# A change to a kernel

A Trainium2 kernel in Tile for eight cores. Each change is traced through the code before it is run; then its result is given, and at the end why.

## The reference

~~~python
import numpy as np
import jax
import jax.numpy as jnp
def _softmax(x, axis=-1):
    return jax.nn.softmax(x, axis=axis)
def _gelu(x):
    return jax.nn.gelu(x, approximate=True)
def _silu(x):
    return jax.nn.silu(x)
def _sigmoid(x):
    return jax.nn.sigmoid(x)
def _layernorm(x, axis=-1, eps=1e-05):
    m = jnp.mean(x, axis=axis, keepdims=True)
    v = jnp.var(x, axis=axis, keepdims=True)
    return (x - m) / jnp.sqrt(v + eps)
def _scatter_add(tgt, idx, src, axis=0):
    return tgt.at[idx].add(src)
def _segment_sum(src, seg, n):
    return jax.ops.segment_sum(src, seg, n)
kernel_name = 'mk_xattn_seq_d1_seqx_r4_30b351'
def setup_float32(seed: int=0):
    np.random.seed(seed)
    _w = jnp.asarray
    def _rec_inputs():
        import jax
        import jax.numpy as jnp
        _rk = jax.random.key(0)
        x = -0.0001233 + 1 * jax.random.normal(jax.random.fold_in(_rk, 1), (128, 128, 320), jnp.float32)
        _lenS = 128 - jax.random.randint(jax.random.fold_in(_rk, 7), (128,), 0, max(1, 128 // 4) + 1, jnp.int32)
        _lenS2 = 128 - jax.random.randint(jax.random.fold_in(_rk, 8), (128,), 0, max(1, 128 // 4) + 1, jnp.int32)
        _ctx_2048P = jax.random.normal(jax.random.fold_in(_rk, 11), (128, 16, 512), jnp.float32)
        _ctx_2048c = jax.random.dirichlet(jax.random.fold_in(_rk, 511), 0.3 * jnp.ones((16,), jnp.float32), (128, 128))
        _ctx_2048t = jnp.einsum('bsk,bkd->bsd', _ctx_2048c, _ctx_2048P)
        _ctx_2048t = _ctx_2048t * jax.lax.rsqrt(jnp.mean(jnp.square(_ctx_2048t)) + 1e-12) * 0.953939
        ctx_2048 = 0.00266749 + 0.998873 * (_ctx_2048t + 0.3 * jax.random.normal(jax.random.fold_in(_rk, 611), (128, 128, 512), jnp.float32))
        return (x, ctx_2048)
    x, ctx_2048 = _rec_inputs()
    def _L0_xattn_setup():
        import jax, jax.numpy as jnp
        import numpy as np
        B, S, C = (2, 1024, 320)
        CA = 512
        HEADS = 20
        HD = C // HEADS
        N_TXT, N_OBJ, N_OTH, N_IP = (77, 4, 4, 16)
        SCALE_OBJ = SCALE_OTH = SCALE_IP = 1.0
        RESCALE = 1.0
        def _heads(x):
            b, l, _ = x.shape
            return x.reshape(b, l, HEADS, HD).transpose(0, 2, 1, 3)
        def _merge(x):
            b, h, l, d = x.shape
            return x.transpose(0, 2, 1, 3).reshape(b, l, h * d)
        def _sdpa(q, k, v):
            scale = 1.0 / np.sqrt(HD).astype(np.float32)
            s = jnp.einsum('bhqd,bhkd->bhqk', q, k) * scale
            p = jax.nn.softmax(s, axis=-1)
            return jnp.einsum('bhqk,bhkd->bhqd', p, v)
        key = jax.random.key(0)
        ks = jax.random.split(key, 16)
        g = lambda k, shp, fan: jax.random.normal(k, shp, jnp.float32) / np.sqrt(fan).astype(np.float32)
        return {'hidden_states': jax.random.normal(ks[0], (B, S, C), jnp.float32), 'encoder_hidden_states': jax.random.normal(ks[1], (B, N_TXT + N_OBJ + N_OTH + N_IP, CA), jnp.float32), 'to_q_w': g(ks[2], (C, C), C), 'to_k_w': g(ks[3], (CA, C), CA), 'to_v_w': g(ks[4], (CA, C), CA), 'to_k_object_w': g(ks[5], (CA, C), CA), 'to_v_object_w': g(ks[6], (CA, C), CA), 'to_k_others_w': g(ks[7], (CA, C), CA), 'to_v_others_w': g(ks[8], (CA, C), CA), 'to_k_ip_w': g(ks[9], (CA, C), CA), 'to_v_ip_w': g(ks[10], (CA, C), CA), 'to_out_w': g(ks[11], (C, C), C), 'to_out_b': jnp.zeros((C,), jnp.float32)}
    _L0_xattn_all = _L0_xattn_setup()
    _L0_xattn_in = {k: v for k, v in _L0_xattn_all.items() if k in ('to_q_w', 'to_k_w', 'to_v_w', 'to_k_object_w', 'to_v_object_w', 'to_k_others_w', 'to_v_others_w', 'to_k_ip_w', 'to_v_ip_w', 'to_out_w', 'to_out_b')}
    del _L0_xattn_all
    return {'x': x, 'ctx_2048': ctx_2048, 'L0_xattn_to_q_w': _L0_xattn_in['to_q_w'], 'L0_xattn_to_k_w': _L0_xattn_in['to_k_w'], 'L0_xattn_to_v_w': _L0_xattn_in['to_v_w'], 'L0_xattn_to_k_object_w': _L0_xattn_in['to_k_object_w'], 'L0_xattn_to_v_object_w': _L0_xattn_in['to_v_object_w'], 'L0_xattn_to_k_others_w': _L0_xattn_in['to_k_others_w'], 'L0_xattn_to_v_others_w': _L0_xattn_in['to_v_others_w'], 'L0_xattn_to_k_ip_w': _L0_xattn_in['to_k_ip_w'], 'L0_xattn_to_v_ip_w': _L0_xattn_in['to_v_ip_w'], 'L0_xattn_to_out_w': _L0_xattn_in['to_out_w'], 'L0_xattn_to_out_b': _L0_xattn_in['to_out_b']}
def reference_float32(x, ctx_2048, L0_xattn_to_q_w, L0_xattn_to_k_w, L0_xattn_to_v_w, L0_xattn_to_k_object_w, L0_xattn_to_v_object_w, L0_xattn_to_k_others_w, L0_xattn_to_v_others_w, L0_xattn_to_k_ip_w, L0_xattn_to_v_ip_w, L0_xattn_to_out_w, L0_xattn_to_out_b):
    import jax
    import jax.numpy as jnp
    def _L0_xattn_ref(hidden_states, encoder_hidden_states, to_q_w, to_k_w, to_v_w, to_k_object_w, to_v_object_w, to_k_others_w, to_v_others_w, to_k_ip_w, to_v_ip_w, to_out_w, to_out_b):
        import jax, jax.numpy as jnp
        import numpy as np
        B, S, C = (2, 1024, 320)
        CA = 512
        HEADS = 20
        HD = C // HEADS
        N_TXT, N_OBJ, N_OTH, N_IP = (77, 4, 4, 16)
        SCALE_OBJ = SCALE_OTH = SCALE_IP = 1.0
        RESCALE = 1.0
        def _heads(x):
            b, l, _ = x.shape
            return x.reshape(b, l, HEADS, HD).transpose(0, 2, 1, 3)
        def _merge(x):
            b, h, l, d = x.shape
            return x.transpose(0, 2, 1, 3).reshape(b, l, h * d)
        def _sdpa(q, k, v):
            scale = 1.0 / np.sqrt(HD).astype(np.float32)
            s = jnp.einsum('bhqd,bhkd->bhqk', q, k) * scale
            p = jax.nn.softmax(s, axis=-1)
            return jnp.einsum('bhqk,bhkd->bhqd', p, v)
        residual = hidden_states
        end = N_TXT
        ehs_txt = encoder_hidden_states[:, :end]
        ehs_obj = encoder_hidden_states[:, end:end + N_OBJ]
        ehs_oth = encoder_hidden_states[:, end + N_OBJ:end + N_OBJ + N_OTH]
        ehs_ip = encoder_hidden_states[:, end + N_OBJ + N_OTH:]
        q = _heads(hidden_states @ to_q_w)
        h_txt = _sdpa(q, _heads(ehs_txt @ to_k_w), _heads(ehs_txt @ to_v_w))
        h_obj = _sdpa(q, _heads(ehs_obj @ to_k_object_w), _heads(ehs_obj @ to_v_object_w))
        h_oth = _sdpa(q, _heads(ehs_oth @ to_k_others_w), _heads(ehs_oth @ to_v_others_w))
        h_ip = _sdpa(q, _heads(ehs_ip @ to_k_ip_w), _heads(ehs_ip @ to_v_ip_w))
        out = _merge(h_txt) + SCALE_OBJ * _merge(h_obj) + SCALE_OTH * _merge(h_oth) + SCALE_IP * _merge(h_ip)
        out = out @ to_out_w + to_out_b
        out = (out + residual) / RESCALE
        return out
    x = _L0_xattn_ref(x, ctx_2048, L0_xattn_to_q_w, L0_xattn_to_k_w, L0_xattn_to_v_w, L0_xattn_to_k_object_w, L0_xattn_to_v_object_w, L0_xattn_to_k_others_w, L0_xattn_to_v_others_w, L0_xattn_to_k_ip_w, L0_xattn_to_v_ip_w, L0_xattn_to_out_w, L0_xattn_to_out_b)
    return x
_drawn_inputs = setup_float32
def setup_float32(seed=0):
    import zlib
    import numpy as np
    out = dict(_drawn_inputs(seed))
    spreads = {'L0_xattn_to_out_b': (0.0, 0.1)}
    factors = {}
    for name, (base, spread) in spreads.items():
        noise = np.random.default_rng([zlib.crc32(name.encode()), seed]).standard_normal(out[name].shape)
        drawn = base * np.exp(spread * noise) if base else spread * noise
        out[name] = jnp.asarray(drawn.astype(out[name].dtype))
    for name, factor in factors.items():
        out[name] = (out[name] * factor).astype(out[name].dtype)
    return out
def setup_inputs():
    return {k: jnp.asarray(v).astype(jnp.bfloat16) for k, v in setup_float32(0).items()}
def reference(**inputs):
    out = reference_float32(**{k: v.astype(jnp.float32) for k, v in inputs.items()})
    return jax.tree.map(lambda v: v.astype(jnp.bfloat16), out)
~~~

## The kernel

This version passes the check below.

~~~python
import contextlib
import itertools
from concourse import mybir, bass
from concourse.libnrt import get_dma_mask_from_physical, logical_to_physical_core_id, PhysicalAddress
from concourse.masks import make_identity
P = 128
BF = mybir.dt.bfloat16
F32 = mybir.dt.float32
AF = mybir.ActivationFunctionType
ALU = mybir.AluOpType
AX = mybir.AxisListType
NB, S, C, CA, H, D = 16, 128, 320, 512, 20, 16
SEGS = [(0, 0, 77, 0), (3, 85, 128, 77)]
NK = 120
PFX = "L0_xattn_to_"
WK = ["k_w", "k_object_w", "k_others_w", "k_ip_w"]
WV = ["v_w", "v_object_w", "v_others_w", "v_ip_w"]
NCHUNK = 8
PER = NB // NCHUNK
NLAND = 4
SEND = 17
BIG = 2.0 ** 90
PE_SUM, PE_RES = 6, 7
SPLIT = 5
TR, OP, LATE = 13, 15, 8
PTB = (3, 3, 3)
MANUAL = {mybir.EngineType.SP, mybir.EngineType.Pool}
def input_shard_spec():
    return {}
def kernel(tc, ins, outs):
    nc = tc.nc
    x, ctx = ins["x"], ins["ctx_2048"]
    out = outs[0]
    ov = out.rearrange("b q c -> q b c")
    w = {k[len(PFX):]: v for k, v in ins.items() if k.startswith(PFX)}
    NG = NB // 4
    keep = contextlib.ExitStack()
    const = keep.enter_context(tc.sbuf_pool(name="const", bufs=1))
    ps = keep.enter_context(tc.psum_pool(name="ps", bufs=2))
    with (
        keep,
        contextlib.ExitStack() as fast,
    ):
        big = fast.enter_context(tc.sbuf_pool(name="big", bufs=1))
        work = fast.enter_context(tc.sbuf_pool(name="work", bufs=2))
        wq = const.tile([P, 6, C], BF, name="wq")
        wkv = [const.tile([P, 4, 2 * C], BF, name=f"wkv{s}") for s in range(4)]
        wo = const.tile([P, 3, C], BF, name="wo")
        bias = const.tile([P, C], BF, name="bias")
        xTs = [big.tile([P, 5, 256], BF, name=f"xT{g}") for g in range(NG)]
        cTs = [big.tile([P, 4, 512], BF, name=f"cT{g}") for g in range(NG)]
        vaug = [big.tile([P, 4, 4, H, D + 1], BF, name=f"vaug{i}") for i in range(2)]
        st = [big.tile([P, 4, H, D + 1], BF, name=f"st{i}") for i in range(2)]
        wide = lambda j: PER * C + 2 * (j % NLAND == NLAND - 1)
        mine = [big.tile([P, wide(j)], BF, name=f"mine{j}") for j in range(NCHUNK)]
        land = [big.tile([P, 7, wide(j)], BF, name=f"land{j}") for j in range(NLAND)]
        ident = const.tile([P, P], BF, name="ident")
        mk = const.tile([P, 4], F32, name="mk")
        me = const.tile([P, 1], F32, name="me")
        mo = const.tile([P, 1], F32, name="mo")
        rsum = const.tile([P, 4 * H], F32, name="rsum")
        esum = const.tile([P, NB, 3], F32, name="esum")
        ones = const.tile([P, 1], BF, name="ones")
        spsum = ps.tile([P, 2, 512], F32, name="s", tag="s")
        pid = nc.sync.partition_id()
        def load_xT(g):
            src = x[bass.ds(pid * NB + 4 * g, 4)].rearrange("b (i t) c -> (b i) (t c)", t=2)
            nc.sync.dma_start_transpose(out=xTs[g][:], in_=src)
        def load_cT(g):
            nc.sync.dma_start_transpose(out=cTs[g][:], in_=ctx[bass.ds(pid * NB + 4 * g, 4)].rearrange("b s c -> (b s) c"))
        def load_xn(g):
            xn = work.tile([P, 4, C], BF, name="xn")
            nc.sync.dma_start(out=xn[:], in_=x[bass.ds(pid * NB + 4 * g, 4)].rearrange("b q c -> q b c"))
            return xn
        def load_k(eng, s):
            eng.dma_start(out=wkv[s][:, :, 0:C], in_=w[WK[s]].rearrange("(k p) c -> p k c", p=P))
        def load_v(eng, s):
            eng.dma_start(out=wkv[s][:, :, C:2 * C], in_=w[WV[s]].rearrange("(k p) c -> p k c", p=P))
        qw, ow = w["q_w"], w["out_w"]
        nc.scalar.dma_start(out=wq[:, 0:2, :], in_=qw[0:256].rearrange("(k p) c -> p k c", p=P))
        nc.scalar.dma_start(out=wq[0:64, 2, :], in_=qw[256:320])
        nc.scalar.dma_start(out=wq[64:128, 3, :], in_=qw[0:64])
        nc.scalar.dma_start(out=wq[:, 4:6, :], in_=qw[64:320].rearrange("(k p) c -> p k c", p=P))
        load_k(nc.scalar, 0)
        load_xT(0)
        cs = const.tile([NB, 8, CA], BF, name="cs")
        nc.sync.dma_start(out=cs[:], in_=ctx[bass.ds(pid * NB, NB), 77:85, :])
        load_cT(0)
        for i in (3, 1, 2):
            load_k(nc.sync, i)
        for i in (1, 2, 0, 3):
            load_v(nc.sync, i)
        load_xT(1)
        junk = const.tile([P, 512], BF, name="junk")
        nc.gpsimd.memset(junk[:], 0.0)
        nc.vector.memset(wq[64:128, 2, :], 0.0)
        nc.vector.memset(wq[0:64, 3, :], 0.0)
        nc.gpsimd.memset(mk[:], 1.0)
        nc.gpsimd.memset(rsum[:], 0.0)
        nc.gpsimd.memset(ones[:], 1.0)
        nc.gpsimd.memset(land[-1][:, :, PER * C:], 0.0)
        nc.gpsimd.memset(mine[-1][:, PER * C:], 0.0)
        nc.gpsimd.affine_select(out=mk[:], in_=mk[:], pattern=[[-32, 4]], compare_op=ALU.is_ge, fill=0.0, base=0, channel_multiplier=1)
        nc.gpsimd.affine_select(out=mk[:], in_=mk[:], pattern=[[32, 4]], compare_op=ALU.is_ge, fill=0.0, base=15, channel_multiplier=-1)
        nc.vector.tensor_reduce(out=me[:], in_=mk[:], axis=AX.X, op=ALU.add)
        nc.vector.tensor_scalar(mo[:], me[:], -1.0, 1.0, ALU.mult, ALU.add)
        make_identity(nc, ident[:])
        nc.vector.memset(vaug[0][:], 0.0)
        nc.vector.memset(st[0][:, :, :, D:D + 1], 1.0)
        nc.vector.memset(st[1][:, :, :, D:D + 1], 1.0)
        nc.gpsimd.memset(vaug[1][:], 0.0)
        def misc(shape, dt=F32):
            return ps.tile(shape, dt, name="m", tag="m")
        def proj(g, zs):
            xT, cT = xTs[g], cTs[g]
            if g not in res:
                q = work.tile([P, 5, 256], BF, name="q")
                ke = work.tile([P, 5, 256], BF, name="ke")
                ko = work.tile([P, 5, 256], BF, name="ko")
                kr = work.tile([P, 3, 512], BF, name="kr")
                res[g] = (q, ke, ko, vaug[g % 2], kr)
            q, ke, ko, va, kr = res[g]
            s1 = st[g % 2]
            nz = len(zs)
            nb, z0 = 2 * nz, zs[0]
            bsl = slice(z0, 4, 3 - nz)
            zsl = slice(z0, z0 + nz)
            csl = slice(128 * z0, 128 * (z0 + nz))
            def keys(t, row, a=0, b=NK):
                if isinstance(row, int):
                    return t[:, row, 0:256].rearrange("p (z s) -> p z s", z=2)[:, zsl, a:b]
                return t[:, row, 0:256].rearrange("p n (z s) -> p n z s", z=2)[:, :, zsl, a:b]
            ks = {0: [(0, 0), (1, 1), (2, 2)], 1: [(3, 2), (4, 3), (5, 4)]}
            cv = cT[:].rearrange("p k (b s) -> p k b s", b=4)
            xv = xT[:].rearrange("p k (b i) -> p k b i", b=4)
            def kvproj(col):
                pk = misc([P, nb, 128])
                for s, a, b, o in SEGS:
                    for k in range(4):
                        nc.tensor.matmul(pk[:, :, o:o + b - a], lhsT=wkv[s][:, k, col:col + 128], rhs=cv[:, k, bsl, a:b],
                                         start=k == 0, stop=k == 3)
                return pk
            def kvhalf(pk, i, col):
                for s, a, b, o in SEGS:
                    for k in range(4):
                        for n in range(2):
                            nc.tensor.matmul(pk[64 * n:64 * n + 64, i, :, o:o + b - a], lhsT=wkv[s][:, k, col:col + 64],
                                             rhs=cv[:, k, 2 * n + z0:2 * n + z0 + nz, a:b], start=k == 0, stop=k == 3)
            for m in range(2):
                pq = misc([P, 2, nb, 64])
                for par in range(2):
                    for n, (kw, kx) in enumerate(ks[par]):
                        nc.tensor.matmul(pq[:, par], lhsT=wq[:, kw, m * 128:m * 128 + 128], rhs=xv[:, kx, bsl, :], start=n == 0, stop=n == 2)
                qv = q[:, 2 * m:2 * m + 2, csl].rearrange("p n (b i t) -> p t (n b) i", b=nz, t=2) if nz == 2 else \
                    q[:, 2 * m:2 * m + 2, csl].rearrange("p n (i t) -> p t n i", t=2)
                nc.scalar.copy(qv, pq[:])
                yield
            pq = misc([P, 2, nz, 64])
            for par in range(2):
                for n, (kw, kx) in enumerate(ks[par]):
                    for h in range(2):
                        nc.tensor.matmul(pq[64 * h:64 * h + 64, par], lhsT=wq[:, kw, 256:320],
                                         rhs=xv[:, kx, 2 * h + z0:2 * h + z0 + nz, :], start=n == 0, stop=n == 2)
            nc.scalar.copy(q[:, 4, csl].rearrange("p (b i t) -> p t b i", b=nz, t=2), pq[:])
            yield
            for m in range(2):
                pk = kvproj(128 * m)
                pv_ = pk[:, :, 0:NK].rearrange("p (n b) s -> p n b s", n=2)
                nc.scalar.activation(keys(ke, slice(2 * m, 2 * m + 2)), pv_, AF.Copy, scale=me[:])
                nc.vector.tensor_scalar(keys(ko, slice(2 * m, 2 * m + 2)), pv_, mo[:], None, ALU.mult)
                yield
            pk = misc([P, 1, nz, 128])
            kvhalf(pk, 0, 256)
            nc.scalar.activation(keys(ke, 4), pk[:, 0, :, 0:NK], AF.Copy, scale=me[:])
            nc.vector.tensor_scalar(keys(ko, 4), pk[:, 0, :, 0:NK], mo[:], None, ALU.mult)
            for dst, src in ((ke, kes), (ko, kos)):
                for m in range(2):
                    nc.gpsimd.tensor_copy(keys(dst, slice(2 * m, 2 * m + 2), NK, P), src[:, m, g, :, zsl, :])
                for n in range(2):
                    rr = slice(64 * n, 64 * n + 64)
                    nc.gpsimd.tensor_copy(keys(dst, 4, NK, P)[rr], src[rr, 2, g, n, zsl, :])
            yield
            pk = misc([P, 1, nz, 128])
            kvhalf(pk, 0, C)
            nc.scalar.copy(keys(kr, 0), pk[:, 0, :, 0:NK])
            yield
            for m in range(2):
                pk = kvproj(384 + 128 * m)
                nc.scalar.copy(kr[:, 1 + m, :].rearrange("p (n z s) -> p n z s", n=2, z=2)[:, :, zsl, 0:NK],
                               pk[:, :, 0:NK].rearrange("p (n b) s -> p n b s", n=2))
                yield
            for z in zs:
                tv = misc([P, 5, 128], BF)
                nc.tensor.transpose(tv[0:NK, 0], kr[:, 0, z * 128:z * 128 + NK], ident[:])
                for n in range(2):
                    c0 = (2 * n + z) * 128
                    for m in range(2):
                        nc.tensor.transpose(tv[0:NK, 1 + 2 * n + m], kr[:, 1 + m, c0:c0 + NK], ident[:])
                nc.vector.tensor_copy(s1[0:NK, z:4:2, 0:4, 0:D], tv[0:NK, 0].rearrange("p (b h d) -> p b h d", b=2, d=D))
                nc.vector.tensor_copy(s1[0:NK, z:4:2, 4:H, 0:D], tv[0:NK, 1:5].rearrange("p (b m) (h d) -> p b (m h) d", b=2, d=D))
                if z == zs[-1]:
                    if zs[0] == 0:
                        for s in (1, 2):
                            nc.sync.dma_start(out=vaug[g % 2][NK + 4 * (s - 1):NK + 4 * s, :, s],
                                              in_=vdram[:, :, :].rearrange("(s t b) h d -> s t b h d", s=2, t=4)[s - 1, :, 4 * g:4 * g + 4])
                    for s, a, b, o in SEGS:
                        nc.sync.dma_start(out=va[o:o + b - a, bsl, s], in_=s1[o:o + b - a, bsl])
                yield
        kes = const.tile([P, 3, NG, 2, 2, 8], BF, name="kes")
        kos = const.tile([P, 3, NG, 2, 2, 8], BF, name="kos")
        vsp = const.tile([P, H, D + 1], BF, name="vsp")
        vdram = nc.dram_tensor("vdram", [P, H, D + 1], BF)
        def specials():
            csT = const.tile([P, 4, P], BF, name="csT")
            tc_ = misc([P, 4, 8, NB], BF)
            for k in range(4):
                for t in range(8):
                    nc.tensor.transpose(tc_[:, k, t], cs[:, t, 128 * k:128 * k + 128], ident[0:NB, 0:NB])
            nc.vector.tensor_copy(csT[:], tc_[:].rearrange("p k t b -> p k (t b)"))
            yield
            pk = misc([P, 3, 8, NB])
            for m in range(3):
                for i in range(2):
                    for k in range(4):
                        for n in ((0,) if m < 2 else (0, 1)):
                            rr = slice(0, 128) if m < 2 else slice(64 * n, 64 * n + 64)
                            nc.tensor.matmul(pk[rr, m, 4 * i:4 * i + 4], lhsT=wkv[1 + i][:, k, 128 * m:min(128 * m + 128, C)],
                                             rhs=csT[:, k, 64 * i:64 * i + 64], start=k == 0, stop=k == 3)
            for dst, msk in ((kes, me), (kos, mo)):
                nc.vector.tensor_scalar(dst[:].rearrange("p m g n z s -> p m (g n z) s"), pk[:].rearrange("p m s b -> p m b s"), msk[:], None, ALU.mult)
            yield
            pw = misc([P, C])
            for k in range(4):
                for i in range(2):
                    nc.tensor.matmul(pw[64 * i:64 * i + 64], lhsT=csT[:, k, 64 * i:64 * i + 64], rhs=wkv[1 + i][:, k, C:2 * C],
                                     start=k == 0, stop=k == 3)
            nc.vector.memset(vsp[:, :, D:D + 1], 1.0)
            nc.vector.tensor_copy(vsp[:, :, 0:D], pw[:].rearrange("p (h d) -> p h d", d=D))
            nc.sync.dma_start(out=vdram[:, :, :], in_=vsp[:])
            yield
        res, pts, xbs, ots, ons, tps = {}, {}, {}, {}, {}, {}
        def s_unit(t, u):
            g, p, n = t // 4, t // 2, t % 2
            z = p % 2
            b = z + 2 * n
            q, ke, ko, va, _ = res[g]
            if u == 1:
                return
            us = (2,) if u == 2 else (0, 1)
            w_ = 256 if u == 2 else 512
            sps = {v: ps.tile([P, 2, 512], F32, name="s", tag="s") for v in us}
            c0 = z * 128
            for m in ((2,) if u == 2 else (0, 1)):
                for e, kk in enumerate((ke, ko)):
                    for v in us:
                        for i in range(2):
                            r = 2 * (n if u == 2 else v) + i
                            rr = slice(32 * r, 32 * r + 32)
                            row = 4 if u == 2 else 2 * m + n
                            cc0 = (2 * (m % 2) + e) * 128
                            nc.tensor.matmul(sps[v][:, i, cc0:cc0 + 128], lhsT=kk[rr, row, c0:c0 + 128],
                                             rhs=q[rr, row, c0:c0 + 128], start=True, stop=True, tile_position=(32 * r, 0))
            for v in us:
                pt = work.tile([P, 2, w_], BF, name=f"pt{v}", bufs=PTB[v])
                nc.scalar.activation(pt[:], sps[v][:, :, 0:w_], AF.Exp, scale=0.25, accum_out=esum[:, t, v:v + 1])
                pts[t, v] = pt
        def pv(t, gi):
            g, p, n = t // 4, t // 2, t % 2
            b = p % 2 + 2 * n
            va = res[g][3]
            if gi == 0:
                ons[p, n] = (work.tile([P, 4, C], BF, name="on", bufs=4), work.tile([P, 4 * H], F32, name="rl", bufs=4))
            on, rl = ons[p, n]
            h0, nh = ((0, 7), (7, 7), (14, 6))[gi]
            tg = "m" if t >= NB - 2 and gi == 1 else "o"
            o = ps.tile([P, 7, 4, D + 1], F32, name=tg, tag=tg)
            for j in range(nh):
                h = h0 + j
                m, r, e = h // 8, (h % 8) // 2, h % 2
                pt = pts[t, 2 if m == 2 else r // 2]
                cc0 = (2 * (m % 2) + e) * 128
                nc.tensor.matmul(o[:, j], lhsT=pt[:, r % 2, cc0:cc0 + 128], rhs=va[:, b, :, h, :], start=True, stop=True)
            rv = rl[:, 4 * h0:4 * (h0 + nh)].rearrange("p (h s) -> p h s", s=4)
            nc.vector.reciprocal(rv, o[:, 0:nh, :, D])
            nc.vector.tensor_tensor(on[:].rearrange("p s (h d) -> p h s d", d=D)[:, h0:h0 + nh],
                                    o[:, 0:nh, :, 0:D], rv.unsqueeze(3).to_broadcast([P, nh, 4, D]), ALU.mult)
            if gi == 2 and t < NB - 1:
                nc.gpsimd.tensor_tensor(rsum[:], rsum[:], rl[:], ALU.add)
            elif gi == 2:
                tot = work.tile([P, 3], F32, name="tot", bufs=1)
                for i, part in enumerate((esum[:].rearrange("p b u -> p (b u)"), rsum[:], rl[:])):
                    nc.vector.tensor_reduce(out=tot[:, i:i + 1], in_=part, axis=AX.X, op=ALU.add)
                nc.vector.tensor_tensor(tot[:, 0:1], tot[:, 0:1], tot[:, 1:2], ALU.add)
                nc.vector.tensor_tensor(mine[-1][:, PER * C:PER * C + 1], tot[:, 0:1], tot[:, 2:3], ALU.add)
            if gi == 2 and p < PE_SUM:
                t2 = work.tile([P, 2, C], BF, name="t2")
                nc.gpsimd.tensor_tensor(t2[:], on[:, 0:2], on[:, 2:4], ALU.add)
                os_ = work.tile([P, 1, C], BF, name="os", bufs=4)
                nc.gpsimd.tensor_tensor(os_[:, 0], t2[:, 0], t2[:, 1], ALU.add)
                ons[p, n] = (os_, rl)
        def trans(p):
            ot = work.tile([P, 5, 128], BF, name="ot")
            tp = misc([P, 5, 128], BF)
            for n in range(2):
                src = ons[p, n][0]
                for m in range(2):
                    nc.tensor.transpose(tp[:, 2 * n + m], src[:, 0, m * 128:m * 128 + 128], ident[:])
                nc.tensor.transpose(tp[64 * n:64 * n + 64, 4], src[:, 0, 256:320], ident[:])
            nc.vector.tensor_copy(ot[:], tp[:])
            ots[p] = ot
        def trans_sum(p, n):
            if n == 0:
                ots[p] = work.tile([P, 5, 128], BF, name="ot")
            ot, src = ots[p], ons[p, n][0]
            tp = ps.tile([P, 4, 128], F32, name="s", tag="s")
            for m in range(3):
                w_ = 128 if m < 2 else 64
                dst = tp[:, m] if m < 2 else tp[64 * n:64 * n + 64, 2]
                for k in range(4):
                    nc.tensor.matmul(dst, lhsT=src[:, k, m * 128:m * 128 + w_], rhs=ident[:], start=k == 0, stop=k == 3)
            nc.scalar.copy(ot[:, 2 * n:2 * n + 2], tp[:, 0:2])
            nc.scalar.copy(ot[64 * n:64 * n + 64, 4], tp[64 * n:64 * n + 64, 2])
        def oproj(p, ns=(0, 1)):
            g, z = divmod(p, 2)
            ot = ots[p]
            if len(ns) == 2:
                pos = [misc([P, C]) for n in ns]
                for n in ns:
                    nc.tensor.matmul(pos[n][:], lhsT=ot[:, 2 * n], rhs=wo[:, 0], start=True, stop=False)
                    nc.tensor.matmul(pos[n][:], lhsT=ot[:, 2 * n + 1], rhs=wo[:, 1], start=False, stop=False)
                for n in ns:
                    rr = slice(64 * n, 64 * n + 64)
                    nc.tensor.matmul(pos[n][:], lhsT=ot[rr, 4], rhs=wo[rr, 2], start=False, stop=True)
                for n in ns:
                    nc.vector.tensor_tensor(mine[p][:, n * C:n * C + C], pos[n][:], xbs[g][1][:, z + 2 * n], ALU.add)
                return
            for n in ns:
                po = misc([P, C])
                rr = slice(64 * n, 64 * n + 64)
                if p >= PE_RES:
                    nc.tensor.matmul(po[:], lhsT=ident[:], rhs=xbs[g][0][:, z + 2 * n], start=True, stop=False)
                    nc.tensor.matmul(po[:], lhsT=ident[:], rhs=bias[:], start=False, stop=False)
                nc.tensor.matmul(po[:], lhsT=ot[:, 2 * n], rhs=wo[:, 0], start=p < PE_RES, stop=False)
                nc.tensor.matmul(po[:], lhsT=ot[:, 2 * n + 1], rhs=wo[:, 1], start=False, stop=False)
                nc.tensor.matmul(po[:], lhsT=ot[rr, 4], rhs=wo[rr, 2], start=False, stop=True)
                dst = mine[p][:, n * C:n * C + C]
                if p < PE_RES:
                    nc.vector.tensor_tensor(dst, po[:], xbs[g][1][:, z + 2 * n], ALU.add)
                else:
                    nc.scalar.copy(dst, po[:])
        def residual_load(g):
            xbs[g] = (load_xn(g), work.tile([P, 4, C], F32, name="xb"))
        def residual(g, z):
            xn, xb = xbs[g]
            nc.gpsimd.tensor_tensor(xb[:, z:z + 3:2], xn[:, z:z + 3:2], bias[:].unsqueeze(1).to_broadcast([P, 2, C]), ALU.add)
        def obatches(r, j):
            b0 = r * NB + 4 * (j // 2) + j % 2
            return ov[:, b0:b0 + 3:2, :]
        def oothers(j, n):
            return out.rearrange("(r b) q c -> q r b c", r=8)[:, 1:8, 4 * (j // 2) + j % 2 + 2 * n, :]
        ENG = [mybir.EngineType.Pool, mybir.EngineType.SP]
        units = [(j, n) for j in range(NCHUNK) for n in ((None,) if j < SPLIT else (0, 1))]
        first_half = sum(j < NLAND for j, n in units)
        def part(j, n):
            i = units.index((j, n))
            cols = slice(0, PER * C) if n is None else slice(n * C, n * C + C + 2 * n * (j == NCHUNK - 1))
            return i - first_half * (j >= NLAND), cols
        def own(j, ns=(0, 1)):
            sl = slice(ns[0], ns[-1] + 1)
            nc.sync.dma_start(out=obatches(0, j)[:, sl], in_=mine[j][:, 0:PER * C].rearrange("p (n c) -> p n c", c=C)[:, sl])
        def send(cc, j, first, n=None):
            k, cols = part(j, n)
            for arm in tc.SwitchCoreId(ENG, n=256):
                r = arm.logical % 8
                if r == 0:
                    if first:
                        cc.wait_entry_barrier(synchronizes=[])
                    if n is None:
                        own(j)
                else:
                    ph = logical_to_physical_core_id(arm.logical - r, arm.pa.node_id, trn_type="TRN2")
                    pa = PhysicalAddress.from_phys(ph)
                    mask = get_dma_mask_from_physical(arm.pa.phys, ph)
                    cc.remote_dma(land[j % NLAND][:, r - 1, cols], mine[j][:, cols], remote_sem=cc.sems[k],
                                  pid=pa.pnc, routing_id=pa.rid, dma_engine_mask=mask)
        def store(cc, j, n=None):
            k, cols = part(j, n)
            l = land[j % NLAND]
            for arm in tc.SwitchCoreId(ENG, n=256):
                if arm.logical % 8 == 0:
                    cc.wait_inc(cc.sems[k], 80, acquire=[l[:, :, cols]])
                    for i in range(2) if n is None else (n,):
                        nc.sync.dma_start(out=oothers(j, i), in_=l[:, :, i * C:i * C + C])
                    if n == 0 and j > SPLIT:
                        own(j - 1)
                    if n == 1 and j == NCHUNK - 1:
                        own(j, (0,))
                        own(j, (1,))
        NP = 2 * NG
        todo = {}
        def at(i, f, *a):
            todo.setdefault(i, []).append((f, a))
        for t in range(NB):
            b = 3 * t
            for u in range(3):
                at(b + u, s_unit, t, u)
                at(b + 3 + u, pv, t, u)
        for p in range(NP):
            b = 6 * p
            if p < PE_RES:
                at(b + 4, residual, p // 2, p % 2)
            if p < PE_SUM:
                at(b + TR, trans, p)
                at(b + OP, oproj, p)
            else:
                for n in range(2):
                    at(b + 3 * n + LATE, trans_sum, p, n)
                    at(b + 3 * n + LATE + 1, oproj, p, (n,))
        last = max(todo)
        sched = tc.manual_schedule(engines=MANUAL)
        sched.__enter__()
        def warm(n):
            for _ in range(n):
                nc.tensor.matmul(spsum[:, 0, :], lhsT=junk[:, 0:128], rhs=junk[:], start=True, stop=True)
        warm(14)
        spec = specials()
        halves = [proj(0, (z,)) for z in range(2)]
        def take(z, n):
            for _ in range(n):
                next(halves[z])
        take(0, 1)
        warm(4)
        take(0, 1)
        next(spec)
        warm(4)
        take(0, 1)
        warm(4)
        take(0, 2)
        next(spec)
        take(0, 1)
        next(spec)
        load_cT(1)
        take(0, 4)
        nc.sync.dma_start(out=wo[:, 0:2, :], in_=ow[0:256].rearrange("(k p) c -> p k c", p=P))
        nc.sync.dma_start(out=wo[0:64, 2, :], in_=ow[256:320])
        nc.sync.dma_start(out=wo[64:128, 2, :], in_=ow[256:320])
        nc.sync.dma_start(out=bias[:], in_=w["out_b"][:].unsqueeze(0).to_broadcast([P, C]))
        def gather(cc, j, first):
            if j < SPLIT:
                i = 6 * j + (SEND if j < PE_SUM else LATE + 4)
                at(i, send, cc, j, first)
                at(i + (3 if j < SPLIT - 1 else 1), store, cc, j)
            else:
                for n in range(2):
                    i = 6 * j + (LATE + 1 + 3 * n if j >= PE_SUM else OP + 1 + n)
                    at(i, send, cc, j, first, n)
                    at(i, store, cc, j, n)
        feed = iter(())
        def run(lo, hi):
            nonlocal feed
            for i in range(lo, hi):
                if i == 0:
                    feed = itertools.chain(halves[1], proj(1, (0, 1)))
                if i == 12:
                    feed = proj(2, (0, 1))
                if i in (2, 6):
                    g = 2 + i // 6
                    load_xT(g)
                    load_cT(g)
                    residual_load(g - 2)
                if i == 24:
                    feed = itertools.chain(proj(3, (0,)), proj(3, (1,)))
                if i % 12 == 6 and 12 < i < 12 * NG - 12:
                    residual_load(i // 12 + 1)
                n = {0: 4, 1: 4, 2: 4}.get(i, 1)
                for f, a in todo.get(i, ()):
                    f(*a)
                for _ in range(n):
                    next(feed, None)
        cut = 6 * (NLAND - 1) + SEND + 4
        assert cut <= 6 * NLAND + SEND
        run(0, 12)
        for g in range(NG):
            nc.gpsimd.tensor_copy(land[0][0:1, 0, g:g + 1], xTs[g][0:1, 4, 0:1])
            nc.gpsimd.tensor_copy(land[0][0:1, 0, 8 + g:9 + g], cTs[g][0:1, 3, 0:1])
        with tc.collective(replica_groups=[list(range(8))], shared_outs=[l[:] for l in land], sems=NLAND, alternate_barrier_sems=True) as cc:
            for j in range(NLAND):
                gather(cc, j, j == 0)
            run(12, cut)
        with tc.collective(replica_groups=[list(range(8))], shared_outs=[l[:] for l in land], sems=len(units) - first_half, alternate_barrier_sems=True) as cc:
            for j in range(NLAND, NCHUNK):
                gather(cc, j, j == NLAND)
            run(cut, last + 1)
        sched.__exit__(None, None, None)
        tsum = ps.tile([1, 8], F32, name="m", tag="m")
        nc.tensor.matmul(tsum[:, 0:1], lhsT=ones[:], rhs=mine[-1][:, PER * C:PER * C + 1], start=True, stop=True)
        nc.tensor.matmul(tsum[:, 1:8], lhsT=ones[:], rhs=land[-1][:, :, PER * C], start=True, stop=True)
        good = const.tile([1, 8], F32, name="good")
        fine = const.tile([1, 1], F32, name="fine")
        nc.vector.tensor_scalar(good[:], tsum[:], BIG, None, ALU.is_le)
        nc.vector.tensor_reduce(out=fine[:], in_=good[:], axis=AX.X, op=ALU.min)
        fine = nc.values_load(fine[:].bitcast(mybir.dt.int32), min_val=0, max_val=0x3F800000)
        fast.close()
        fb = keep.enter_context(tc.sbuf_pool(name="fb", bufs=1))
        with tc.If(fine == 0):
            exact(nc, tc, fb, ps, x, ctx, out, wq, wkv, wo, bias, ident, me, mo)
def exact(nc, tc, fb, ps, x, ctx, out, wq, wkv, wo, bias, ident, me, mo):
    segs = [(0, 77), (77, 81), (81, 85), (85, 128)]
    cm = fb.tile([P, 4, 4, P], BF, name="cm")
    nc.vector.memset(cm[:], 0.0)
    def misc(shape, dt=F32):
        return ps.tile(shape, dt, name="m", tag="m")
    with tc.For_i(0, 8 * NB) as b:
        xn = fb.tile([P, C], BF, name="xn")
        cn = fb.tile([P, CA], BF, name="cn")
        nc.sync.dma_start(out=xn[:], in_=x[bass.ds(b, 1)].rearrange("b q c -> q (b c)"))
        nc.sync.dma_start(out=cn[:], in_=ctx[bass.ds(b, 1)].rearrange("b s c -> s (b c)"))
        tp = misc([P, 8, P], BF)
        width = (P, P, C - 2 * P)
        for m, w_ in enumerate(width):
            nc.tensor.transpose(tp[0:w_, m], xn[:, P * m:P * m + w_], ident[:])
        for k in range(4):
            nc.tensor.transpose(tp[:, 3 + k], cn[:, P * k:P * k + P], ident[:])
        xT = fb.tile([P, 3, P], BF, name="xT")
        cT = fb.tile([P, 4, P], BF, name="cT")
        nc.vector.tensor_copy(xT[:, 0:2], tp[:, 0:2])
        nc.vector.tensor_copy(xT[0:64, 2], tp[0:64, 2])
        nc.vector.tensor_copy(cT[:], tp[:, 3:7])
        for s, (a, e) in enumerate(segs):
            nc.vector.tensor_copy(cm[:, s, :, a:e], cT[:, :, a:e])
        q = fb.tile([P, 3, P], BF, name="q")
        kk = [fb.tile([P, 3, P], BF, name=f"kk{i}") for i in range(2)]
        for m, w_ in enumerate(width):
            pq = misc([P, 2, P])
            for k, h_ in enumerate(width):
                nc.tensor.matmul(pq[0:w_, 0], lhsT=wq[0:h_, k, P * m:P * m + w_], rhs=xT[0:h_, k], start=k == 0, stop=k == 2)
            for s, (a, e) in enumerate(segs):
                for k in range(4):
                    nc.tensor.matmul(pq[0:w_, 1, a:e], lhsT=wkv[s][:, k, P * m:P * m + w_], rhs=cT[:, k, a:e], start=k == 0, stop=k == 3)
            nc.vector.tensor_copy(q[0:w_, m], pq[0:w_, 0])
            for i, msk in enumerate((me, mo)):
                nc.vector.tensor_scalar(kk[i][0:w_, m], pq[0:w_, 1], msk[0:w_], None, ALU.mult)
        pv = misc([P, C])
        for i, (s, k) in enumerate(itertools.product(range(4), range(4))):
            nc.tensor.matmul(pv[:], lhsT=cm[:, s, k], rhs=wkv[s][:, k, C:2 * C], start=i == 0, stop=i == 15)
        vn = fb.tile([P, C], BF, name="vn")
        nc.vector.tensor_copy(vn[:], pv[:])
        on = fb.tile([P, C], BF, name="on")
        for u, (ms, v) in enumerate((((0, 1), 0), ((0, 1), 1), ((2,), 0))):
            G = 2 * len(ms)
            sp = ps.tile([P, 2, 512], F32, name="s", tag="s")
            for m in ms:
                for e in range(2):
                    for i in range(2):
                        r = 2 * v + i
                        rr = slice(32 * r, 32 * r + 32)
                        c0 = (2 * (m % 2) + e) * P
                        nc.tensor.matmul(sp[:, i, c0:c0 + P], lhsT=q[rr, m], rhs=kk[e][rr, m], start=True, stop=True, tile_position=(32 * r, 0))
            sv = sp[:, :, 0:G * P].rearrange("p i (g k) -> p i g k", k=P)
            mx = fb.tile([P, 2, G, 4], F32, name=f"mx{u}")
            den = fb.tile([P, 2, G, 4], F32, name=f"den{u}")
            ex = fb.tile([P, 2, G, P], F32, name=f"ex{u}")
            pn = fb.tile([P, 2, G, P], BF, name=f"pn{u}")
            for s, (a, e) in enumerate(segs):
                nc.vector.tensor_reduce(out=mx[:, :, :, s], in_=sv[:, :, :, a:e], axis=AX.X, op=ALU.max)
                for i in range(2):
                    nc.vector.tensor_tensor(ex[:, i, :, a:e], sv[:, i, :, a:e], mx[:, i, :, s:s + 1].to_broadcast([P, G, e - a]), ALU.subtract)
            nc.scalar.activation(ex[:], ex[:], AF.Exp, scale=0.25)
            for s, (a, e) in enumerate(segs):
                nc.vector.tensor_reduce(out=den[:, :, :, s], in_=ex[:, :, :, a:e], axis=AX.X, op=ALU.add)
            nc.vector.reciprocal(den[:], den[:])
            for s, (a, e) in enumerate(segs):
                for i in range(2):
                    nc.vector.tensor_tensor(pn[:, i, :, a:e], ex[:, i, :, a:e], den[:, i, :, s:s + 1].to_broadcast([P, G, e - a]), ALU.mult)
            pt = ps.tile([P, 2 * G, P], BF, name="s", tag="s")
            for i in range(2):
                for h in range(G):
                    nc.tensor.transpose(pt[:, G * i + h], pn[:, i, h], ident[:])
            pb = fb.tile([P, 2 * G, P], BF, name=f"pb{u}")
            nc.vector.tensor_copy(pb[:], pt[:])
            po = misc([P, 2 * G, D])
            for i in range(2):
                for h in range(G):
                    head = 8 * ms[h // 2] + 2 * (2 * v + i) + h % 2
                    nc.tensor.matmul(po[:, G * i + h], lhsT=pb[:, G * i + h], rhs=vn[:, D * head:D * head + D], start=True, stop=True)
                    nc.vector.tensor_copy(on[:, D * head:D * head + D], po[:, G * i + h])
        tq = misc([P, 3, P], BF)
        oT = fb.tile([P, 3, P], BF, name="oT")
        for m, w_ in enumerate(width):
            nc.tensor.transpose(tq[0:w_, m], on[:, P * m:P * m + w_], ident[:])
            nc.vector.tensor_copy(oT[0:w_, m], tq[0:w_, m])
        py = misc([P, C])
        for k, h_ in enumerate(width):
            nc.tensor.matmul(py[:], lhsT=oT[0:h_, k], rhs=wo[0:h_, k], start=k == 0, stop=k == 2)
        xb = fb.tile([P, C], F32, name="xb")
        y = fb.tile([P, C], BF, name="y")
        nc.vector.tensor_tensor(xb[:], xn[:], bias[:], ALU.add)
        nc.vector.tensor_tensor(y[:], py[:], xb[:], ALU.add)
        nc.sync.dma_start(out=out[bass.ds(b, 1)].rearrange("b q c -> q (b c)"), in_=y[:])
~~~

## The check

Each version is built for the chip and then run in the instruction-level simulator with its race detector on. The run must end, and the outputs must be finite and agree with the reference within bounds. A version can fail by a data race, a semaphore race, a deadlock, NaN or inf, wrong values, a read of memory that it has not written, or a refusal by the build. The simulator fills memory that was never written with NaN and refuses most reads of bytes that still belong to an earlier tile. Tile gives a tile its slot at its first write; tiles of one tag take their slots in the order in which the code first writes them, while other ready work may be reordered; a deadlock over slots is found when the kernel is built. The race detector takes semaphore waits and drains, with what follows from them, as order. Queue order serves between TensorE's matmuls and transposes, except in the row-tile case below; on another engine it does not order a compute instruction's write after an earlier compute instruction's read, whatever the distance. It also counts as data races, when nothing orders them, two engines on one PSUM bank and 32-partition quadrant, reads included; two matmuls from different row tiles of one tiling mode into one bank and quadrant; and two Pool instructions in which different Q7 cores both read or both write the same 16 partitions, the cores being counted from each operand's start partition. A wait on an engine's compute instruction covers its earlier compute instructions. Most reads of SBUF or PSUM bytes last written under another tensor's name are refused, padding included.

## Change 1, to the kernel above

~~~diff
--- before.py
+++ after.py
@@ -438,9 +438,11 @@
         take(0, 2)
         next(spec)
         take(0, 1)
+        take(1, 3)
+        take(1, 3)
         next(spec)
+        take(0, 4)
         load_cT(1)
-        take(0, 4)
         nc.sync.dma_start(out=wo[:, 0:2, :], in_=ow[0:256].rearrange("(k p) c -> p k c", p=P))
         nc.sync.dma_start(out=wo[0:64, 2, :], in_=ow[256:320])
         nc.sync.dma_start(out=wo[64:128, 2, :], in_=ow[256:320])
@@ -472,7 +474,7 @@
                     feed = itertools.chain(proj(3, (0,)), proj(3, (1,)))
                 if i % 12 == 6 and 12 < i < 12 * NG - 12:
                     residual_load(i // 12 + 1)
-                n = {0: 4, 1: 4, 2: 4}.get(i, 1)
+                n = {0: 3, 1: 2}.get(i, 1)
                 for f, a in todo.get(i, ()):
                     f(*a)
                 for _ in range(n):
~~~

### Trace

1. Hunks.
   - Hunk 1 adds `take(1, 3)` twice after the sixth step of `halves[0]`. These touch q, ke and ko columns for z=1, tag "m" PSUM, and reads of kes/kos. It also moves `load_cT(1)`, an SP transpose into cTs[1], behind `take(0, 4)`.
   - Hunk 2 changes the feed counts from {0:4, 1:4, 2:4} to {0:3, 1:2}, with 1 for every other i.

2. Length of the generators. One `proj(0, (z,))` yields q twice, q half once, K twice, K half once, V half once, V twice, and transpose once, which is 10. `proj(1, (0, 1))` has two transposes, so 11. `halves[0]` is taken 1+1+1+2+1+4 = 10 times in both versions. `halves[1]` is now taken 6 times before `run`, leaving 4. `next(halves[z])` therefore never meets StopIteration.

3. Does the feed still finish before it is replaced at i=12? Before, 4+4+4+9 = 21 = 10+11. Now i=0 gives 3, i=1 gives 2, and i=2..11 give 10, so 15. What remains is 4+11 = 15. `proj(1)` takes its last step, with its vaug[1] DMAs, at i=11, and the `feed = proj(2, (0, 1))` line drops nothing.

4. Does the early half read kes or kos before they are written? Its sixth step runs `nc.gpsimd.tensor_copy(keys(dst, ...), src[:, m, g, :, zsl, :])`. The second `next(spec)` writes both from pk with `tensor_scalar`, and it stands after `take(0, 2)`, ahead of the insertion. The copies therefore follow the writers in code, and Tile's access history orders Pool behind VectorE. This closes.

5. Is `res[0]` ready? The first `take(0, 1)` created it, so `halves[1]` finds `g in res` and shares q, ke, ko and kr. With z0=1, `csl` is 128:256 and `zsl` is 1:2. `bsl` is slice(1, 4, 2), batches 1 and 3, giving two batches for nb=2. Half 0 wrote columns 0:128, so the bytes are disjoint.

6. Could kr be overwritten before half 0 transposes it? The six early steps end with the K half; kr is first written in step 7. `take(0, 4)` writes and transposes its z=0 parts first, and half 1's steps 7 to 9 come at i=0. The columns are disjoint as well.

7. Inputs of the early steps. They read xTs[0], cTs[0], wq and `wkv[0]`/`wkv[3]` K columns, all loaded on SP or ACT ahead of this point. The zero blocks of wq come from the two VectorE memsets. No V weight is needed yet.

8. Tag "m" has 2 slots. Each early step allocates its tile, uses it and drops it before its yield, and specials holds no "m" tile over a yield either. Slot waits go only to code that comes earlier, so no cycle forms. The tile for `pw` simply comes six tiles later.

9. vdram. The third `next(spec)` issues the `vdram` write, and the tenth step of `halves[0]` reads it. That order is kept: spec, then `take(0, 4)`. Only the unrelated transpose left the gap. The two DMAs share SP's queue, which does not order data by itself; the dependency must come from tracking of the vdram access, and the removed transpose carried no such dependency.

10. Moved `load_cT(1)`. On the manual SP queue it now follows vaug DMAs that wait for PE, ScalarE and VectorE work. That work needs cT0 and the weights, all earlier on SP, so nothing waits on cT1. The first reader of cT1 is the K step of `proj(1)`. Its step 1 is at i=1 (after half 1's tenth step), so K begins at i=4, after the load. All the transposes remain on SP, one stream.

11. Consumers.
    - Trip i=0: `s_unit(0, 0)` reads z=0, complete.
    - Trip i=6: `s_unit(2, 0)` reads z=1 q/ke/ko, complete before `run`; `pv(2, 0)` at i=9 reads vaug batch 1, filled by half 1's tenth step at i=1.
    - Trip i=12: `s_unit(4, 0)` reads res[1], finished by i=11.
    - From i=2 onward step k of `proj(1)` falls on trip k, as before from k=2; only step 1 moved, to i=1. The work slots for q, ke, ko and kr are still taken in the order group 0, group 1, group 2.

12. Pool neighbours. The added early copies with `rr` starting at partition 64 put different Q7 cores on partitions that the full copies also use. The z=1 bytes differ from half 0's, in both kes and ke, and within one half the row-4 bytes differ from rows 0..3. No byte is read or written twice by different cores. Residual and rsum work on Pool comes later in program order and nothing earlier waits on it.

13. Weighing. No allocation or operand shape changes, and the collectives begin after i=11 with the same contents. The riskiest new access is the early Pool read of kes/kos, closed by the second `next(spec)` standing before it. The exact feed count closes at 15 = 15. The forecast is that the version passes; the residue of doubt is in how waits fall on the reordered DMAs.

Verdict before the run: it passes the check (chance of passing: 92 in 100).

### Result

The version passed the check.

## Why change 1 passed

A near version produced NaN or inf:

~~~text
concourse.bass_interp.WorkerFailure: Worker process crashed during simulation: 1 (exit code 1), 2 (exit code 1), 3 (exit code 1), 4 (exit code 1), 5 (exit code 1), 6 (exit code 1), 7 (exit code 1), 8 (exit code 1)
Worker 1 raised bass_rust.NonfiniteError: rl_1049 has 57344 nonfinite elements, 100%
(The other workers' errors are in this exception's `raised`, and on stderr.)
~~~

From that version to this one:

~~~diff
--- before.py
+++ after.py
@@ -475,5 +475,5 @@
                 if i % 12 == 6 and 12 < i < 12 * NG - 12:
                     residual_load(i // 12 + 1)
-                n = {0: 2, 1: 2}.get(i, 1)
+                n = {0: 3, 1: 2}.get(i, 1)
                 for f, a in todo.get(i, ()):
                     f(*a)
~~~

The schedule has a count to meet at `if i == 12: feed = proj(2, (0, 1))`, which discards whatever the old feed still holds. After the six early steps, 4 steps of `halves[1]` and 11 of `proj(1, (0, 1))` remain. `{0: 3, 1: 2}.get(i, 1)` draws 3 + 2 + 10 = 15 before trip 12.

The near version's `{0: 2, 1: 2}` draws 14. The eleventh step of `proj(1, (0, 1))`, lost there, holds the z=1 transposes and every DMA of group 1 into `vaug[1]`; the z=0 transposes are in the tenth step, which still runs. The tile keeps only `nc.gpsimd.memset(vaug[1][:], 0.0)`, so nothing is unwritten, but the ones in column D never arrive. `pv(4, 0)`, placed at trip 15, multiplies by zeros, and `nc.vector.reciprocal(rv, o[:, 0:nh, :, D])` takes 1/0.

The message fits: 57344 = 128 × 7 × 4 × 16, which is `rv.unsqueeze(3).to_broadcast([P, nh, 4, D])` with nh = 7. The likely reporter is therefore the multiply that reads `rl`; the message names no instruction. The deciding rule comes from the code: a replaced generator's remaining steps are never traced, so no dependency tracking can restore them.

The trace in hindsight. The forecast was right. Step 3 decided it: 3 + 2 + 10 = 15 against 4 + 11 = 15, with `vaug[1]`'s DMAs named in the last step. The near version, one draw short, shows that this equality has no slack. One detail of step 10 is false: not all the weights are earlier on SP, since `wq` and the K half of `wkv[0]` are loaded through `nc.scalar`, as step 7 allows; they are issued earlier too, so its conclusion stands. Step 12 argues from disjoint bytes, while the check states the Pool race by 16 partitions; what speaks for the added copies is that each half of the kernel before the change already has the same pairs, and that kernel passes. Step 2's 10 and 11 steps, step 10's K step at trip 4 and step 11's trips 6, 9 and 12 recount correctly. The pass settles for the checker the closing doubt about "waits fall on the reordered DMAs", and step 9's reliance on tracking of `vdram`, an assumption about the builder. Chip behaviour was not run.

To carry over. When generator steps move ahead of a loop that feeds them by count, recount the steps drawn before each line that replaces the feed, and check what the last step writes: a buffer pre-set to zero turns a dropped step into a division by zero rather than an unwritten read.
